# A change to a kernel

A Trainium2 kernel in raw Bass. Each change is traced through the code before it is run; then its result is given, and at the end why.

## The inputs

From the reference program:

~~~python
kernel_name = 'mk_rec_standalone_d1_rec_r8_6bdfae'
_drawn_inputs = setup_inputs
def setup_inputs(seed: int=0):
    np.random.seed(seed)
    _w = jnp.asarray
    def _rec_inputs():
        import jax
        import jax.numpy as jnp
        _rk = jax.random.key(seed)
        r_M = -0.00340659 + 1.00146 * jax.random.normal(jax.random.fold_in(_rk, 1), (512, 512), jnp.float32)
        r_mask = jax.random.bernoulli(jax.random.fold_in(_rk, 2), 0.8999, (1, 512, 6250))
        return (r_M, r_mask)
    r_M, r_mask = _rec_inputs()
    def _L0_rec_setup():
        import jax, jax.numpy as jnp
        import numpy as np
        HEADS = 8
        DIM_HEADS = 64
        LN_EPS = 1e-05
        def layer_norm(x):
            mu = jnp.mean(x, axis=-1, keepdims=True)
            var = jnp.var(x, axis=-1, keepdims=True)
            return (x - mu) / jnp.sqrt(var + LN_EPS)
        key = jax.random.key(seed)
        ks = jax.random.split(key, 12)
        e, n, M_dim, d = (256, 6250, 512, 256)
        inner = HEADS * DIM_HEADS
        s = lambda fan: 1.0 / np.sqrt(fan)
        return {'M': jax.random.normal(ks[0], (e, M_dim), jnp.float32), 'x': jax.random.normal(ks[1], (n, d), jnp.float32), 'mask': jax.random.bernoulli(ks[2], 0.9, (1, e, n)), 'Wq': jax.random.normal(ks[3], (inner, M_dim), jnp.float32) * s(M_dim), 'Wkv': jax.random.normal(ks[4], (2 * inner, d), jnp.float32) * s(d), 'bkv': jax.random.normal(ks[5], (2 * inner,), jnp.float32) * 0.01, 'Wo': jax.random.normal(ks[6], (M_dim, inner), jnp.float32) * s(inner), 'bo': jax.random.normal(ks[7], (M_dim,), jnp.float32) * 0.01, 'W1': jax.random.normal(ks[8], (4 * M_dim, M_dim), jnp.float32) * s(M_dim), 'b1': jax.random.normal(ks[9], (4 * M_dim,), jnp.float32) * 0.01, 'W2': jax.random.normal(ks[10], (M_dim, 4 * M_dim), jnp.float32) * s(4 * M_dim), 'b2': jax.random.normal(ks[11], (M_dim,), jnp.float32) * 0.01}
    _L0_rec_all = _L0_rec_setup()
    _L0_rec_in = {k: v for k, v in _L0_rec_all.items() if k in ('x', 'Wq', 'Wkv', 'bkv', 'Wo', 'bo', 'W1', 'b1', 'W2', 'b2')}
    del _L0_rec_all
    return {'r_M': r_M, 'r_mask': r_mask, 'L0_rec_x': _L0_rec_in['x'], 'L0_rec_Wq': _L0_rec_in['Wq'], 'L0_rec_Wkv': _L0_rec_in['Wkv'], 'L0_rec_bkv': _L0_rec_in['bkv'], 'L0_rec_Wo': _L0_rec_in['Wo'], 'L0_rec_bo': _L0_rec_in['bo'], 'L0_rec_W1': _L0_rec_in['W1'], 'L0_rec_b1': _L0_rec_in['b1'], 'L0_rec_W2': _L0_rec_in['W2'], 'L0_rec_b2': _L0_rec_in['b2']}
def setup_inputs(seed=0):
    import zlib
    import numpy as np
    out = dict(_drawn_inputs(seed))
    spreads = {}
    factors = {'L0_rec_bkv': 5.271, 'L0_rec_bo': 5.614, 'L0_rec_b1': 8.0, 'L0_rec_b2': 6.723}
    for name, (base, spread) in spreads.items():
        noise = np.random.default_rng([zlib.crc32(name.encode()), seed]).standard_normal(out[name].shape)
        drawn = base * np.exp(spread * noise) if base else spread * noise
        out[name] = jnp.asarray(drawn.astype(out[name].dtype))
    for name, factor in factors.items():
        out[name] = (out[name] * factor).astype(out[name].dtype)
    return out
~~~

## The kernel

This version passes the check below. Parts that the changes do not touch are left out, as marked.

~~~python
from contextlib import ExitStack
import concourse.bass as bass
from concourse import mybir
from concourse.alu_op_type import AluOpType as ALU
ACT = mybir.ActivationFunctionType
F32 = mybir.dt.float32
F32R = mybir.dt.float32r
BF16 = mybir.dt.bfloat16
U8 = mybir.dt.uint8
P = 128
E = 512
N = 6250
D = 256
DM = 512
INNER = 512
HEADS = 8
DH = 64
FF = 2048
QT = E // P
PAIRS = HEADS // 2
U = 2 * QT
KT = 7
CHUNK = KT * P
CHUNKS = -(-N // CHUNK)
NPAD = CHUNKS * CHUNK
HALF = CHUNK // 2
TV = 2 * KT
FT = FF // P
DC = D // P
MC = DM // P
KEYS_AT = 3
BIG = 2.0 ** 100
EPS = 1e-5
HALVES = [(half, to) for half in range(2) for to in range(2)]
SCALE = DH ** -0.5
TERMS = ((0, 0), (0, 1), (1, 0))
V_SLOTS = -(-KT // 2)
PRE = 2
ACT_COPIES = (0, 1, 2, 4, 6, 8, 10, 12, 13)
TP_USES = (TV + 1) // 3
BODY = PAIRS * U + V_SLOTS + PAIRS
def chunk_schedule(first, last):
    out = []
    def products(p, start, keys, ahead):
        done = start
        parts = [[("K", k, 0), ("H", k, 0), ("H", k, 1)] if i == 0 else [("L", k, 0), ("L", k, 1)]
                 for k in keys for i in range(2)]
        while ahead < 2:
            out.append(("T", p, ahead))
            ahead += 1
        if p + 1 < PAIRS:
            out.append(("E", p + 1, start - 1))
        for k in range(KT):
            while ahead < min(TV, 2 * k + 4):
                out.append(("T", p, ahead))
                ahead += 1
            out.extend([("W", p, 2 * k), ("W", p, 2 * k + 1)])
            if k == 1:
                out.append(("Z", p, 0))
            if p + 1 < PAIRS and done < U:
                for _ in range(2):
                    if done < U:
                        out.extend([("S", p + 1, done)])
                        if done > start:
                            out.append(("E", p + 1, done - 1))
                        done += 1
            elif k >= KEYS_AT:
                if p + 1 < PAIRS and k == (KEYS_AT + 1 if keys else KEYS_AT):
                    out.append(("E", p + 1, U - 1))
                for _ in range(len(keys)):
                    if parts:
                        out.extend(parts.pop(0))
        for part in parts:
            out.extend(part)
    def output(p):
        return [] if first and p < 0 else [("F", p, 0), ("A", p, 0)]
    for p in range(PAIRS):
        keys = (2, 3) if p == 0 else () if p == 1 or last else (PAIRS + p - 2,)
        copy = [] if first and p <= 1 else [("C", p - 2, 0)]
        if p == 1 and not first:
            out.extend([*copy, ("V", 0, 0), ("S", 1, 0), ("T", 0, 0),
                        ("V", 0, 1), *output(-1), ("S", 1, 1), ("E", 1, 0), ("T", 0, 1),
                        ("V", 0, 2), ("S", 1, 2), ("E", 1, 1), ("T", 0, 2), ("V", 0, 3), ("S", 1, 3), ("E", 1, 2)])
            if not last:
                out.append(("X", 0, 0))
            products(0, 4, keys, 3)
            continue
        if first and p == 0:
            for i in range(V_SLOTS):
                out.extend([("S", 0, i), ("V", 0, i)] + ([("E", 0, i - 1)] if i else []))
            for i, k in enumerate(keys):
                at = V_SLOTS + 2 * i
                out.extend([("S", 0, at), ("E", 0, at - 1), ("K", k, 0), ("S", 0, at + 1), ("E", 0, at),
                            ("H", k, 0), ("H", k, 1), ("L", k, 0), ("L", k, 1)])
            out.append(("E", 0, U - 1))
            continue
        out.extend([("S", p, 0), *copy, *output(p - 2), ("S", p, 1)])
        if first and p == 1:
            out.extend([("T", 0, 0), ("T", 0, 1), ("E", 1, 0), ("X", 0, 0)])
            products(0, 2, keys, 2)
        else:
            out.extend([("T", p - 1, 0), ("T", p - 1, 1), ("E", p, 0)])
            products(p - 1, 2, keys, 2)
    if last:
        tail = PAIRS - 1
# ... lines 106 to 109 left out
def build(nc, x, mask, mt, mn, wq, wk, wv, bk, bv, wo, bo, w1, b1, w2, b2, out):
    with ExitStack() as ctx:
        def sb(name, shape, dt, where=ctx):
            return where.enter_context(nc.sbuf_tensor(name, shape, dt))
        def psum(name, shape):
            return ctx.enter_context(nc.psum_tensor(name, shape, F32))
        def sem(name):
            return ctx.enter_context(nc.semaphore(name))
        slot = psum("slot", [P, 2, 2, 512])
        tp = psum("tp", [P, 3, 512])
        outT = psum("outT", [P, 512])
        ident = sb("ident", [P, P], F32)
        q2 = [sb("q2_hi", [P, HEADS, E], F32R), sb("q2_lo", [P, HEADS, E], F32R)]
        acc = sb("acc", [P, PAIRS, QT, P], F32)
        bk_sb = sb("bk_sb", [P, PAIRS], F32)
        bv_sb = sb("bv_sb", [P, PAIRS], F32)
        b1_sb = sb("b1_sb", [P, FT], F32)
# ... lines 127 to 136 left out
        wk2 = [sb("wk_hi", [P, DC, INNER], F32R, att), sb("wk_lo", [P, DC, INNER], F32R, att)]
        wv2 = [sb("wv_hi", [P, DC, INNER], F32R, att), sb("wv_lo", [P, DC, INNER], F32R, att)]
        x_raw = sb("x_raw", [P, DC, CHUNK], F32, att)
        x2 = [sb("x_hi", [P, DC, CHUNK], F32R, att), sb("x_lo", [P, DC, CHUNK], F32R, att)]
        kst = sb("kst", [P, HEADS, CHUNK], F32R, att)
# ... lines 142 to 177 left out
        x_in, mask_in, bk_in, bias_in = sem("x_in"), sem("mask_in"), sem("bk_in"), sem("bias_in")
# ... lines 179 to 181 left out
        zeroed, ident_ready = sem("zeroed"), sem("ident_ready")
        mt_hi, wq_hi, wk_hi, wv_hi = sem("mt_hi_s"), sem("wq_hi_s"), sem("wk_hi_s"), sem("wv_hi_s")
        mt_lo, wq_lo, wk_lo, wv_lo = sem("mt_lo_s"), sem("wq_lo_s"), sem("wk_lo_s"), sem("wv_lo_s")
        xhi_ready, xlo_ready = sem("xhi_ready"), sem("xlo_ready")
        filled = [sem("filled0"), sem("filled1")]
        drained = [sem("drained0"), sem("drained1")]
        q_filled = sem("q_filled")
        qhi_done, qlo_done, khi_done = sem("qhi_done"), sem("qlo_done"), sem("khi_done")
        q_placed = [sem(f"q_placed{p}") for p in range(PAIRS)]
        lower_ready = sem("lower_ready")
        exp_done = sem("exp_done")
        tp_filled = [sem(f"tp_filled{b}") for b in range(3)]
        tp_copied = [sem(f"tp_copied{b}") for b in range(3)]
# ... lines 195 to 208 left out
        down_done, z_ready = sem("down_done"), sem("z_ready")
        def in_register(eng, value):
            return value if isinstance(value, int) else eng.to_reg(value)
        def rows(half):
            return slice(DH * half, DH * half + DH)
        def x_taken(c):
            return c + 2
        def q_bank(p):
            return tp[:, p] if p < 3 else outT[:]
        def slot_use(c, i):
            g = PRE + i
            return g % 2, c * (BODY // 2) + g // 2
        def slot_plan(sched):
            plan, i = {}, 0
            for step in sched:
                if step[0] in "SVK":
                    plan[step] = i
                    i += 1
            return plan
        def pair_no(c, p):
            return c * PAIRS + p
        def tp_use(n, i):
            return i % 3, n * TP_USES + i // 3
        def chunks(eng, body):
            body(0, chunk_schedule(True, False))
            mid = chunk_schedule(False, False)
            with eng.Fori(1, CHUNKS - 1) as c:
                body(c, mid)
            body(CHUNKS - 1, chunk_schedule(False, True))
        def hidden_tiles(eng, body):
            for j in range(2):
                body(0, j)
            with eng.Fori(2, FT - 3, 2) as i:
                for j in range(2):
                    body(i, j)
            for j in range(2):
                body(FT - 2, j)
        def per_head(stat, p):
            v = stat[:, p, :].rearrange("p (h t) -> p t h", h=2)
            return v.unsqueeze(3).to_broadcast([P, QT, 2, DH])
        def head(p, h):
            start = P * (p % PAIRS) + DH * h
            return slice(start, start + DH)
        def by_head(t):
            return t.rearrange("p t (h d) -> p t h d", h=2)
        block = ctx.enter_context(nc.Block())
        @block.sync
        def _(sp):
            sp.dma_start(wk_raw[:], wk).then_inc(wk_in, 16)
            for b in range(2):
                cols = slice(b * HALF, b * HALF + HALF)
                sp.dma_start(x_raw[:, :, cols], x[0, :, :, cols]).then_inc(x0_in[b], 16)
            for i in range(2):
                part = slice(i * MC // 2, (i + 1) * MC // 2)
                sp.dma_start(mt_raw[:, part], mt[:, part]).then_inc(mt_in[i], 16)
                sp.dma_start(wq_raw[:, part], wq[:, part]).then_inc(wq_in[i], 16)
            sp.dma_start(bk_sb[:], bk).then_inc(bk_in, 16)
            sp.dma_start(mask_raw[:], mask[0]).then_inc(mask_in, 16)
            sp.dma_start(wv_raw[:], wv).then_inc(wv_in, 16)
            sp.dma_start(bv_sb[:], bv).then_inc(bias_in, 16)
            sp.dma_start(b1_sb[:], b1).then_inc(bias_in, 16)
            sp.dma_start(bo_sb[:], bo.to_broadcast([P, DM])).then_inc(bias_in, 16)
            sp.dma_start(b2_sb[:], b2.to_broadcast([P, DM])).then_inc(bias_in, 16)
            for p in range(PAIRS):
                for part, done in enumerate((qhi_done, qlo_done)):
                    sp.wait_ge(done, p + 1)
                    for half in range(2):
                        sp.dma_start(q2[part][rows(1 - half), 2 * p + half].bitcast(F32),
                                     q2[part][rows(half), 2 * p + half].bitcast(F32)).then_inc(q_placed[p], 16)
            with sp.Fori(1, CHUNKS) as c:
                taken, lowered = in_register(sp, x_taken(c - 1)), in_register(sp, c * QT)
                sp.wait_ge(wk_in, 16)
                sp.wait_ge(xhi_ready, taken)
                sp.wait_ge(xlo_ready, taken)
                sp.wait_ge(lower_ready, lowered)
                sp.dma_start(x_raw[:], x[bass.ds(c, 1)].rearrange("a p k n -> (a p) k n")).then_inc(x_in, 16)
                sp.dma_start(mask_raw[:], mask[bass.ds(c, 1)].rearrange("a p k n -> (a p) k n")).then_inc(mask_in, 16)
            sp.wait_ge(stats_kept, 2 * CHUNKS * PAIRS)
            sp.wait_ge(tp_copied[2], CHUNKS * PAIRS * TP_USES)
            sp.dma_start(wo_raw[:], wo).then_inc(wo_in, 16)
            sp.dma_start(m_res[:], mn).then_inc(mres_in, 16)
            for j in range(2):
                sp.dma_start(w1_raw[:, j], w1[j]).then_inc(w1_in[j], 16)
                sp.dma_start(w2_raw[:, j], w2[j]).then_inc(w2_in[j], 16)
            with sp.Fori(2, FT - 1, 2) as i:
                for j in range(2):
                    for taken in (w1hi, w1lo, w2hi, w2lo):
                        sp.wait_ge(taken, i - 1 + j)
                    sp.dma_start(w1_raw[:, j], w1[bass.ds(i + j, 1)].rearrange("a p k n -> (a p) k n")).then_inc(w1_in[j], 16)
                    sp.dma_start(w2_raw[:, j], w2[bass.ds(i + j, 1)].rearrange("a p n -> (a p) n")).then_inc(w2_in[j], 16)
            for t in range(QT):
                sp.wait_ge(z_ready, t + 1)
                sp.dma_start(out[t], norm[:, t]).then_inc(out_done, 16)
            sp.wait_ge(out_done, 16 * QT)
        @block.gpsimd
        def _(pool):
            nc.gpsimd.memset(ident[:], 0.0).then_inc(zeroed, 1)
            nc.gpsimd.memset(total[:], 0.0)
            nc.gpsimd.memset(acc[:], 0.0)
            nc.gpsimd.memset(negmax_old[:], 3e38).then_inc(zeroed, 1)
            pool.wait_ge(zeroed, 2)
            nc.gpsimd.affine_select(out=ident[:], in_=ident[:], compare_op=ALU.not_equal, fill=1.0, base=0,
                                    pattern=[[-1, P]], channel_multiplier=1).then_inc(ident_ready, 1)
            def lower_tile(t):
                nc.gpsimd.tensor_scalar(lower[:, t], mask_raw[:, t], -1.0, -BIG, ALU.add, ALU.mult).then_inc(lower_ready, 1)
            pool.wait_ge(mask_in, 16)
            for t in range(2):
                lower_tile(t)
            pool.wait_ge(wv_hi, 1)
            nc.gpsimd.tensor_tensor(wv2[1][:], wv_raw[:], wv2[0][:], ALU.subtract).then_inc(wv_lo, 1)
            for t in range(2, QT):
                lower_tile(t)
            def body(c, sched):
                plan = slot_plan(sched)
                if isinstance(c, int) and c == CHUNKS - 1:
                    pool.wait_ge(lower_ready, CHUNKS * QT)
                    nc.gpsimd.memset(lower[:, :, N - c * CHUNK:], 2 * BIG).then_inc(lower_ready, 1)
                for step in sched:
                    kind, p, i = step
                    if kind == "Z":
                        n, p = pair_no(c, p), p % PAIRS
                        pool.wait_ge(exp_done, n * U + U)
                        nc.gpsimd.tensor_tensor(drop[:, p], negmax[:, p], negmax_old[:, p], ALU.subtract).then_inc(drop_ready, 1)
                        read = in_register(pool, n + 1)
                        pool.wait_ge(zeroed, 2)
                        pool.wait_ge(drop_ready, read)
                        nc.gpsimd.tensor_copy(negmax_old[:, p], negmax[:, p]).then_inc(stats_kept, 1)
                        pool.wait_ge(alpha_ready, n + 1)
                        nc.gpsimd.tensor_tensor(total[:, p], total[:, p], alpha[:, p], ALU.mult).then_inc(total_scaled, 1)
                        pool.wait_ge(total_scaled, n + 1)
                        nc.gpsimd.tensor_tensor(total[:, p], total[:, p], psumrow[:, p], ALU.add).then_inc(stats_kept, 1)
                        if not isinstance(n, int) or n >= PAIRS:
                            pool.wait_ge(tp_copied[2], (n - PAIRS + 1) * TP_USES + 1)
                        nc.gpsimd.tensor_tensor(by_head(acc[:, p]), by_head(acc[:, p]), per_head(alpha, p), ALU.mult).then_inc(acc_scaled, 1)
                    if kind == "X":
                        j, before = slot_use(c, plan[("V", 0, V_SLOTS - 1)])
                        pool.wait_ge(filled[j], before + 1)
                        pool.wait_ge(xhi_ready, x_taken(c + 1))
                        nc.gpsimd.tensor_tensor(x2[1][:], x_raw[:], x2[0][:], ALU.subtract).then_inc(xlo_ready, 1)
                if not (isinstance(c, int) and c == CHUNKS - 1):
                    pool.wait_ge(mask_in, 16 * (c + 2))
                    for t in range(QT):
                        j, before = slot_use(c, plan[("S", PAIRS - 1, QT + t)])
                        read = in_register(pool, before + 1)
                        pool.wait_ge(zeroed, 2)
                        pool.wait_ge(drained[j], read)
                        lower_tile(t)
            chunks(pool, body)
            pool.wait_ge(wohi, 1)
            nc.gpsimd.tensor_tensor(wo2[1][:], wo_raw[:], wo2[0][:], ALU.subtract).then_inc(wolo, 1)
            pool.wait_ge(mres_in, 16)
            pool.wait_ge(bias_in, 16 * 4)
            nc.gpsimd.tensor_tensor(m_res[:], m_res[:], bo_sb[:].unsqueeze(1).to_broadcast([P, QT, DM]), ALU.add).then_inc(mres_ready, 1)
            def hidden_lo(i, j):
                pool.wait_ge(hidhi, i + j + 1)
                nc.gpsimd.tensor_tensor(hid2[1][:, j], hid[:, j], hid2[0][:, j], ALU.subtract).then_inc(hidlo, 1)
            def inv_deviation(t, before):
                pool.wait_ge(var_ready, before + t + 1)
                nc.gpsimd.tensor_scalar(var_eps[:, t:t + 1], meanvar[:, t, 1:2], EPS, None, ALU.add).then_inc(var_kept, 1)
                pool.wait_ge(var_kept, before + t + 1)
                nc.gpsimd.tensor_tensor(rstd[:, t:t + 1], var_eps[:, t:t + 1], minus_half[:], ALU.pow).then_inc(rstd_ready, 1)
            nc.gpsimd.memset(minus_half[:], -0.5).then_inc(half_ready, 1)
            pool.wait_ge(half_ready, 1)
            for t in range(QT):
                inv_deviation(t, 0)
            for t in range(QT):
                pool.wait_ge(m_ready, t + 1)
                nc.gpsimd.tensor_tensor(m_res[:, t], norm[:, t], b2_sb[:], ALU.add).then_inc(mres2, 1)
            hidden_tiles(pool, hidden_lo)
            for t in range(QT):
                inv_deviation(t, QT)
        @block.scalar
        def _(act):
            def keys_hi(p, j, half):
                nc.scalar.activation(kst[rows(half), 2 * p + half].rearrange("p (b n) -> p b n", b=2),
                                     slot[rows(half), j, :, :HALF], ACT.Identity, bias=bk_sb[rows(half), p:p + 1]).then_inc(khi_done, 1)
            act.wait_ge(wk_in, 16)
            nc.scalar.copy(wk2[0][:], wk_raw[:]).then_inc(wk_hi, 1)
            for b in range(2):
                cols = slice(b * HALF, b * HALF + HALF)
                act.wait_ge(x0_in[b], 16)
                nc.scalar.copy(x2[0][:, :, cols], x_raw[:, :, cols]).then_inc(xhi_ready, 1)
            for i in range(2):
                part = slice(i * MC // 2, (i + 1) * MC // 2)
                act.wait_ge(mt_in[i], 16)
                nc.scalar.copy(mt2[0][:, part], mt_raw[:, part]).then_inc(mt_hi, 1)
                act.wait_ge(wq_in[i], 16)
                nc.scalar.copy(wq2[0][:, part], wq_raw[:, part]).then_inc(wq_hi, 1)
            act.wait_ge(bk_in, 16)
            for p in range(2):
                act.wait_ge(filled[p], 1)
                for half in range(2):
                    keys_hi(p, p, half)
            for p in range(PAIRS):
                act.wait_ge(q_filled, p + 1)
                for half in range(2):
                    last = nc.scalar.activation(q2[0][rows(half), 2 * p + half], q_bank(p)[rows(half)], ACT.Identity, scale=-SCALE)
                last.then_inc(qhi_done, 1)
                if p == 0:
                    act.wait_ge(wv_in, 16)
                    nc.scalar.copy(wv2[0][:], wv_raw[:]).then_inc(wv_hi, 1)
            def body(c, sched):
                plan = slot_plan(sched)
                for step in sched:
                    kind, p, i = step
                    if kind == "E":
                        j, before = slot_use(c, plan[("S", p, i)])
                        act.wait_ge(drained[j], before + 1)
                        unit = prob[:, p % 2, i]
                        nc.scalar.activation(unit, unit, ACT.Exp, bias=negmax[:, p, i:i + 1], scale=-1.0,
                                             accum_out=psumrow[:, p, i:i + 1]).then_inc(exp_done, 1)
                    if kind == "V":
                        j, before = slot_use(c, plan[step])
                        n = min(2, KT - 2 * i)
                        act.wait_ge(filled[j], before + 1)
                        nc.scalar.copy(val[:, 2 * i:2 * i + n], slot[:, j, :n]).then_inc(drained[j], 1)
                    if kind == "H":
                        j, before = slot_use(c, plan[("K", p, 0)])
                        if i == 0:
                            act.wait_ge(filled[j], before + 1)
                        keys_hi(p % PAIRS, j, i)
                    if kind == "T" and i in ACT_COPIES:
                        n = pair_no(c, p) * TV + i
                        b, before = tp_use(pair_no(c, p), i)
                        act.wait_ge(tp_filled[b], before + 1)
                        if not isinstance(n, int) or n >= 4:
                            act.wait_ge(pv_done, n - 3)
                        nc.scalar.copy(pT[:, (p * TV + i) % 4], tp[:, b]).then_inc(tp_copied[b], 1)
                    if kind == "C":
                        n = pair_no(c, p)
                        act.wait_ge(pv_done, (n + 1) * TV)
                        if not isinstance(n, int) or n >= 1:
                            act.wait_ge(tp_filled[2], n * TP_USES)
                        nc.scalar.copy(outT_sb[:], outT[:]).then_inc(outT_copied, 1)
                    if kind == "Z":
                        act.wait_ge(drop_ready, pair_no(c, p) + 1)
                        nc.scalar.activation(alpha[:, p % PAIRS], drop[:, p % PAIRS], ACT.Exp).then_inc(alpha_ready, 1)
                    if kind == "X":
                        j, before = slot_use(c, plan[("V", 0, V_SLOTS - 1)])
                        act.wait_ge(filled[j], before + 1)
                        act.wait_ge(x_in, 16 * (c + 1))
                        nc.scalar.copy(x2[0][:], x_raw[:]).then_inc(xhi_ready, 1)
            chunks(act, body)
            act.wait_ge(wo_in, 16)
            nc.scalar.copy(wo2[0][:], wo_raw[:]).then_inc(wohi, 1)
            def up_weights_hi(n, j):
                act.wait_ge(w1_in[j], (n - j) * 8 + 16)
                nc.scalar.copy(w12[0][:, j], w1_raw[:, j]).then_inc(w1hi, 1)
            def down_weights_hi(n, j):
                act.wait_ge(w2_in[j], (n - j) * 8 + 16)
                nc.scalar.copy(w22[0][:, j], w2_raw[:, j]).then_inc(w2hi, 1)
            for p in range(PAIRS):
                act.wait_ge(aoT_filled, p + 1)
                nc.scalar.activation(ao2[0][:, p], tp[:, p % 2], ACT.Identity, bias=bv_sb[:, p:p + 1]).then_inc(aohi, 1)
            up_weights_hi(0, 0)
            up_weights_hi(1, 1)
            down_weights_hi(0, 0)
            for k in range(MC):
                act.wait_ge(mT_filled, k + 1)
                nc.scalar.copy(mT2[0][:, k], tp[:, k % 2]).then_inc(mThi, 1)
            def hidden_f32(i, j):
                n = i + j
                act.wait_ge(hid_filled, n + 1)
                if not isinstance(n, int) or n >= 2:
                    act.wait_ge(hidlo, n - 1)
                nc.scalar.activation(hid[:, j], tp[:, j], ACT.Relu, bias=b1_sb[:, bass.ds(n, 1)]).then_inc(hid_f32, 1)
                if not isinstance(n, int) or n + 2 < FT:
                    up_weights_hi(n + 2, j)
                if not isinstance(n, int) or n + 1 < FT:
                    if not isinstance(n, int) or n > 0:
                        act.wait_ge(down_done, n)
                    down_weights_hi(n + 1, 1 - j)
            hidden_tiles(act, hidden_f32)
        @block.vector
        def _(dve):
            def keys_lo(p, j, half):
                lo = nc.vector.scalar_tensor_tensor(
                    out=kst[rows(1 - half), 2 * p + half].rearrange("p (b n) -> p b n", b=2),
                    in0=slot[rows(half), j, :, :HALF], scalar=bk_sb[rows(half), p:p + 1],
                    in1=kst[rows(half), 2 * p + half].rearrange("p (b n) -> p b n", b=2), op0=ALU.add, op1=ALU.subtract)
                if half == 1:
                    lo.then_inc(drained[j], 1)
            dve.wait_ge(wk_hi, 1)
            nc.vector.tensor_tensor(wk2[1][:], wk_raw[:], wk2[0][:], ALU.subtract).then_inc(wk_lo, 1)
            for b in range(2):
                cols = slice(b * HALF, b * HALF + HALF)
                dve.wait_ge(xhi_ready, b + 1)
                nc.vector.tensor_tensor(x2[1][:, :, cols], x_raw[:, :, cols], x2[0][:, :, cols], ALU.subtract).then_inc(xlo_ready, 1)
            for i in range(2):
                part = slice(i * MC // 2, (i + 1) * MC // 2)
                dve.wait_ge(mt_hi, i + 1)
                nc.vector.tensor_tensor(mt2[1][:, part], mt_raw[:, part], mt2[0][:, part], ALU.subtract).then_inc(mt_lo, 1)
                dve.wait_ge(wq_hi, i + 1)
                nc.vector.tensor_tensor(wq2[1][:, part], wq_raw[:, part], wq2[0][:, part], ALU.subtract).then_inc(wq_lo, 1)
            dve.wait_ge(bk_in, 16)
            for p in range(2):
                dve.wait_ge(khi_done, 2 * p + 2)
                for half in range(2):
                    keys_lo(p, p, half)
            for p in range(PAIRS):
                dve.wait_ge(qhi_done, p + 1)
                for half in range(2):
                    last = nc.vector.scalar_tensor_tensor(out=q2[1][rows(half), 2 * p + half], in0=q_bank(p)[rows(half)],
                                                          scalar=-SCALE, in1=q2[0][rows(half), 2 * p + half],
                                                          op0=ALU.mult, op1=ALU.subtract)
                last.then_inc(qlo_done, 1)
            dve.wait_ge(zeroed, 2)
            def body(c, sched):
                plan = slot_plan(sched)
                for step in sched:
                    kind, p, i = step
                    if kind == "S":
                        j, before = slot_use(c, plan[step])
                        t = i % QT
                        final = isinstance(c, int) and c == CHUNKS - 1
                        written = in_register(dve, before + 1)
                        masks = taken = None
                        if p == 0 and (i == 0 if final else i < QT):
                            masks = in_register(dve, CHUNKS * QT + 1 if final else c * QT + t + 1)
                        if i == 0 and (not isinstance(c, int) or c > 0):
                            taken = in_register(dve, 2 * (pair_no(c, p) - PAIRS + 1))
                        dve.wait_ge(zeroed, 2)
                        if masks is not None:
                            dve.wait_ge(lower_ready, masks)
                        if taken is not None:
                            dve.wait_ge(stats_kept, taken)
                        dve.wait_ge(filled[j], written)
                        nc.vector.tensor_tensor_reduce(
                            out=prob[:, p % 2, i].rearrange("p (b n) -> p b n", b=2),
                            in0=slot[:, j, :, :HALF], in1=lower[:, t].rearrange("p (b n) -> p b n", b=2),
                            scale=1.0, scalar=negmax_old[:, p, i:i + 1], op0=ALU.add, op1=ALU.min,
                            accum_out=negmax[:, p, i:i + 1]).then_inc(drained[j], 1)
                    if kind == "L":
                        j, before = slot_use(c, plan[("K", p, 0)])
                        dve.wait_ge(khi_done, 2 * (c * PAIRS + p) + 2)
                        keys_lo(p % PAIRS, j, i)
                    if kind == "T" and i not in ACT_COPIES:
                        n = pair_no(c, p) * TV + i
                        b, before = tp_use(pair_no(c, p), i)
                        dve.wait_ge(tp_filled[b], before + 1)
                        if not isinstance(n, int) or n >= 4:
                            dve.wait_ge(pv_done, n - 3)
                        nc.vector.tensor_copy(pT[:, (p * TV + i) % 4], tp[:, b]).then_inc(tp_copied[b], 1)
                    if kind == "A":
                        n = pair_no(c, p)
                        b, before = tp_use(n, TV)
                        dve.wait_ge(acc_scaled, n + 1)
                        dve.wait_ge(tp_filled[b], before + 1)
                        own = acc[:, p % PAIRS].rearrange("p t n -> p (t n)")
                        nc.vector.tensor_tensor(own, own, tp[:, b], ALU.add).then_inc(tp_copied[b], 1)
            chunks(dve, body)
            dve.wait_ge(stats_kept, 2 * CHUNKS * PAIRS)
# ... lines 561 to 569 left out
            def layer_norm(t, src, count):
                nc.vector.tensor_tensor(norm[:, t], src, m_res[:, t], ALU.add).then_inc(ln_step, 1)
                dve.wait_ge(ln_step, count + 1)
                nc.vector.bn_stats(stats[:, t], norm[:, t]).then_inc(ln_step, 1)
                dve.wait_ge(ln_step, count + 2)
                nc.vector.bn_aggr(meanvar[:, t], stats[:, t]).then_inc(var_ready, 1)
            def layer_scale(t, before, done):
                dve.wait_ge(rstd_ready, before + t + 1)
                nc.vector.tensor_scalar(norm[:, t], norm[:, t], meanvar[:, t, 0:1], rstd[:, t:t + 1],
                                        ALU.subtract, ALU.mult).then_inc(done, 1)
            def up_weights_lo(n, j):
                dve.wait_ge(w1hi, n + 1)
                nc.vector.tensor_tensor(w12[1][:, j], w1_raw[:, j], w12[0][:, j], ALU.subtract).then_inc(w1lo, 1)
            def down_weights_lo(n, j):
                dve.wait_ge(w2hi, n + 1)
                nc.vector.tensor_tensor(w22[1][:, j], w2_raw[:, j], w22[0][:, j], ALU.subtract).then_inc(w2lo, 1)
# ... lines 586 to 595 left out
            for k in range(MC):
                dve.wait_ge(mThi, k + 1)
                nc.vector.tensor_tensor(mT2[1][:, k], tp[:, k % 2], mT2[0][:, k], ALU.subtract).then_inc(mTlo, 1)
            def hidden_hi(i, j):
                n = i + j
                dve.wait_ge(hid_f32, n + 1)
                nc.vector.tensor_copy(hid2[0][:, j], hid[:, j]).then_inc(hidhi, 1)
                if not isinstance(n, int) or n + 2 < FT:
                    up_weights_lo(n + 2, j)
                if not isinstance(n, int) or n + 1 < FT:
                    down_weights_lo(n + 1, 1 - j)
# ... lines 607 to 615 left out
        def _(pe):
            def products(dst, stationary, moving, terms):
                for n, (a, b, k) in enumerate(terms):
                    last = nc.tensor.matmul(dst, stationary(a, k), moving(b, k), start=(n == 0), stop=(n == len(terms) - 1))
                return last
            def split(width):
                return [(a, b, k) for a, b in TERMS for k in range(width)]
            def keys_half(p, j, b):
                return products(slot[:, j, b, :HALF], lambda a, k: wk2[a][:, k, P * p:P * p + P],
                                lambda m, k: x2[m][:, k, b * HALF:b * HALF + HALF], split(DC))
            pe.wait_ge(wk_hi, 1)
            pe.wait_ge(wk_lo, 1)
            for b in range(2):
                pe.wait_ge(xhi_ready, b + 1)
                pe.wait_ge(xlo_ready, b + 1)
                for p in range(2):
                    last = keys_half(p, p, b)
                    if b == 1:
                        last.then_inc(filled[p], 1)
            for i in range(2):
                pe.wait_ge(mt_hi, i + 1)
                pe.wait_ge(wq_hi, i + 1)
                pe.wait_ge(mt_lo, i + 1)
                pe.wait_ge(wq_lo, i + 1)
            for p in range(PAIRS):
                products(q_bank(p), lambda a, k: wq2[a][:, k, P * p:P * p + P],
                         lambda b, k: mt2[b][:, k], split(MC)).then_inc(q_filled, 1)
            pe.wait_ge(wv_hi, 1)
            pe.wait_ge(wv_lo, 1)
            pe.wait_ge(ident_ready, 1)
            def body(c, sched):
                plan = slot_plan(sched)
                for step in sched:
                    kind, p, i = step
                    if step in plan:
                        j, before = slot_use(c, plan[step])
                        pe.wait_ge(drained[j], before)
                    if kind == "S":
                        h, t = 2 * p + i // QT, i % QT
                        if isinstance(c, int) and c == 0 and i == 0:
                            pe.wait_ge(q_placed[p], 16 * 4)
                        for part in range(2):
                            for b in range(2):
                                last = nc.tensor.matmul(slot[:, j, b, :HALF], q2[part][:, h, P * t:P * t + P],
                                                        kst[:, h, b * HALF:b * HALF + HALF], start=(part == 0), stop=(part == 1))
                        last.then_inc(filled[j], 1)
                    if kind == "V":
                        for n in range(min(2, KT - 2 * i)):
                            kt = 2 * i + n
                            last = products(slot[:, j, n], lambda a, k: x2[a][:, k, P * kt:P * kt + P],
                                            lambda m, k: wv2[m][:, k], split(DC))
                        last.then_inc(filled[j], 1)
                    if kind == "K":
                        if p == PAIRS:
                            pe.wait_ge(xhi_ready, x_taken(c + 1))
                            pe.wait_ge(xlo_ready, x_taken(c + 1))
                        for b in range(2):
                            last = keys_half(p % PAIRS, j, b)
                        last.then_inc(filled[j], 1)
                    if kind == "T":
                        kt, h = i // 2, i % 2
                        if i == 0 and isinstance(c, int) and c == 0 and p == 0:
                            pe.wait_ge(qlo_done, PAIRS)
                        if kt == 0:
                            pe.wait_ge(exp_done, pair_no(c, p) * U + QT * (h + 1))
                        b, before = tp_use(pair_no(c, p), i)
                        if not isinstance(before, int) or before > 0:
                            pe.wait_ge(tp_copied[b], before)
                        for t in range(QT):
                            last = nc.tensor.transpose(tp[:, b, P * t:P * t + P],
                                                       prob[:, p % 2, QT * h + t, P * kt:P * kt + P], ident[:])
                        last.then_inc(tp_filled[b], 1)
                    if kind == "W":
                        kt, h = i // 2, i % 2
                        if i == 0:
                            if p == 0:
                                for v in (V_SLOTS - 2, V_SLOTS - 1):
                                    vj, v_before = slot_use(c, plan[("V", 0, v)])
                                    pe.wait_ge(drained[vj], v_before + 1)
                            if not isinstance(c, int) or pair_no(c, p) > 0:
                                pe.wait_ge(outT_copied, pair_no(c, p))
# ... lines 697 to 729 left out
            def up(n, j):
                pe.wait_ge(w1lo, n + 1)
                if not isinstance(n, int) or n >= 2:
                    pe.wait_ge(hid_f32, n - 1)
                products(tp[:, j], lambda a, k: w12[a][:, j, k], lambda b, k: mT2[b][:, k], split(MC)).then_inc(hid_filled, 1)
            def down(n, j, first, last_one):
                pe.wait_ge(w2lo, n + 1)
                pe.wait_ge(hidlo, n + 1)
                for t in range(QT):
                    for i, (a, b) in enumerate(TERMS):
                        last = nc.tensor.matmul(slot[:, t // 2, t % 2], hid2[a][:, j, P * t:P * t + P], w22[b][:, j],
                                                start=first and i == 0, stop=last_one and i == len(TERMS) - 1)
                last.then_inc(down_done, 1)
# ... lines 743 to 761 left out
    def rows(w, k):
        return w.T.reshape(k, P, -1).transpose(1, 0, 2)
# ... lines 764 to 780 left out
def kernel(**inputs):
    import numpy as np
    import concourse.bacc as bacc
    from concourse.bass_utils import run_bass_kernel_spmd
    arrays = {f"in_{k}": np.ascontiguousarray(v) for k, v in layouts({k: np.asarray(v) for k, v in inputs.items()}).items()}
    nc = bacc.Bacc("TRN2", target_bir_lowering=False, num_devices=1)
    aps = {k[3:]: nc.dram_tensor(k, v.shape, mybir.dt.from_np(v.dtype), kind="ExternalInput").ap() for k, v in arrays.items()}
    out = nc.dram_tensor("out_z", (QT, P, DM), F32, kind="ExternalOutput").ap()
    build(nc, **aps, out=out)
    r = run_bass_kernel_spmd(nc, [arrays], core_ids=[0])
    return r.results[0]["out_z"].reshape(E, DM)
~~~

## The check

Each version is built for the chip and then run in the instruction-level simulator with its race detector on. The run must end, and the outputs must be finite and agree with the reference within bounds. A version can fail by a data race, a semaphore race, a deadlock, NaN or inf, wrong values, a read of memory that it has not written, or a refusal by the build. The simulator fills memory that was never written with NaN and refuses most reads of bytes that still belong to an earlier tile. The race detector takes semaphore waits and drains, with what follows from them, as order. Queue order serves between TensorE's matmuls and transposes, except in the row-tile case below; on another engine it does not order a compute instruction's write after an earlier compute instruction's read, whatever the distance. It also counts as data races, when nothing orders them, two engines on one PSUM bank and 32-partition quadrant, reads included; two matmuls from different row tiles of one tiling mode into one bank and quadrant; and two Pool instructions in which different Q7 cores both read or both write the same 16 partitions, the cores being counted from each operand's start partition. A wait on an engine's compute instruction covers its earlier compute instructions. Most reads of SBUF or PSUM bytes last written under another tensor's name are refused, padding included.

## Change 1, to the kernel above

~~~diff
--- before.py
+++ after.py
@@ -57,6 +57,8 @@
             out.extend([("W", p, 2 * k), ("W", p, 2 * k + 1)])
             if k == 1:
                 out.append(("Z", p, 0))
+                if p == 0 and not last:
+                    out.append(("X", 0, 0))
             if p + 1 < PAIRS and done < U:
                 for _ in range(2):
                     if done < U:
@@ -65,7 +67,7 @@
                             out.append(("E", p + 1, done - 1))
                         done += 1
             elif k >= KEYS_AT:
-                if p + 1 < PAIRS and k == (KEYS_AT + 1 if keys else KEYS_AT):
+                if p + 1 < PAIRS and k == KEYS_AT:
                     out.append(("E", p + 1, U - 1))
                 for _ in range(len(keys)):
                     if parts:
@@ -81,22 +83,19 @@
             out.extend([*copy, ("V", 0, 0), ("S", 1, 0), ("T", 0, 0),
                         ("V", 0, 1), *output(-1), ("S", 1, 1), ("E", 1, 0), ("T", 0, 1),
                         ("V", 0, 2), ("S", 1, 2), ("E", 1, 1), ("T", 0, 2), ("V", 0, 3), ("S", 1, 3), ("E", 1, 2)])
-            if not last:
-                out.append(("X", 0, 0))
             products(0, 4, keys, 3)
             continue
         if first and p == 0:
-            for i in range(V_SLOTS):
-                out.extend([("S", 0, i), ("V", 0, i)] + ([("E", 0, i - 1)] if i else []))
-            for i, k in enumerate(keys):
-                at = V_SLOTS + 2 * i
-                out.extend([("S", 0, at), ("E", 0, at - 1), ("K", k, 0), ("S", 0, at + 1), ("E", 0, at),
-                            ("H", k, 0), ("H", k, 1), ("L", k, 0), ("L", k, 1)])
+            for i in range(U):
+                out.extend([("S", 0, i)] + ([("V", 0, i)] if i < V_SLOTS else []) + ([("E", 0, i - 1)] if i else []))
+                if i in (1, 3):
+                    k = keys[i // 2]
+                    out.extend([("K", k, 0), ("H", k, 0), ("H", k, 1), ("L", k, 0), ("L", k, 1)])
             out.append(("E", 0, U - 1))
             continue
         out.extend([("S", p, 0), *copy, *output(p - 2), ("S", p, 1)])
         if first and p == 1:
-            out.extend([("T", 0, 0), ("T", 0, 1), ("E", 1, 0), ("X", 0, 0)])
+            out.extend([("T", 0, 0), ("T", 0, 1), ("E", 1, 0)])
             products(0, 2, keys, 2)
         else:
             out.extend([("T", p - 1, 0), ("T", p - 1, 1), ("E", p, 0)])
@@ -116,8 +115,9 @@
         def sem(name):
             return ctx.enter_context(nc.semaphore(name))
         slot = psum("slot", [P, 2, 2, 512])
-        tp = psum("tp", [P, 3, 512])
-        outT = psum("outT", [P, 512])
+        tail = psum("tail", [P, 4, 512])
+        tp = tail[:, :3]
+        outT = tail[:, 3]
         ident = sb("ident", [P, P], F32)
         q2 = [sb("q2_hi", [P, HEADS, E], F32R), sb("q2_lo", [P, HEADS, E], F32R)]
         acc = sb("acc", [P, PAIRS, QT, P], F32)
@@ -185,7 +185,7 @@
         xhi_ready, xlo_ready = sem("xhi_ready"), sem("xlo_ready")
         filled = [sem("filled0"), sem("filled1")]
         drained = [sem("drained0"), sem("drained1")]
-        q_filled = sem("q_filled")
+        q_filled, early_filled, early_placed = sem("q_filled"), sem("early_filled"), sem("early_placed")
         qhi_done, qlo_done, khi_done = sem("qhi_done"), sem("qlo_done"), sem("khi_done")
         q_placed = [sem(f"q_placed{p}") for p in range(PAIRS)]
         lower_ready = sem("lower_ready")
@@ -214,14 +214,18 @@
         def x_taken(c):
             return c + 2
         def q_bank(p):
-            return tp[:, p] if p < 3 else outT[:]
+            return tail[:, p]
+        def early(c, p):
+            return isinstance(c, int) and c == 0 and 2 <= p < PAIRS
+        def key_banks(c, p, j):
+            return tail[:, 2 * p - PAIRS:2 * p - PAIRS + 2, :HALF] if early(c, p) else slot[:, j, :, :HALF]
         def slot_use(c, i):
-            g = PRE + i
+            g = PRE + i if isinstance(c, int) and c == 0 else i
             return g % 2, c * (BODY // 2) + g // 2
-        def slot_plan(sched):
+        def slot_plan(c, sched):
             plan, i = {}, 0
             for step in sched:
-                if step[0] in "SVK":
+                if step[0] in "SV" or step[0] == "K" and not early(c, step[1]):
                     plan[step] = i
                     i += 1
             return plan
@@ -319,7 +323,7 @@
             for t in range(2, QT):
                 lower_tile(t)
             def body(c, sched):
-                plan = slot_plan(sched)
+                plan = slot_plan(c, sched)
                 if isinstance(c, int) and c == CHUNKS - 1:
                     pool.wait_ge(lower_ready, CHUNKS * QT)
                     nc.gpsimd.memset(lower[:, :, N - c * CHUNK:], 2 * BIG).then_inc(lower_ready, 1)
@@ -342,8 +346,12 @@
                         nc.gpsimd.tensor_tensor(by_head(acc[:, p]), by_head(acc[:, p]), per_head(alpha, p), ALU.mult).then_inc(acc_scaled, 1)
                     if kind == "X":
                         j, before = slot_use(c, plan[("V", 0, V_SLOTS - 1)])
-                        pool.wait_ge(filled[j], before + 1)
-                        pool.wait_ge(xhi_ready, x_taken(c + 1))
+                        read, loaded, taken = [in_register(pool, v) for v in (before + 1, 16 * (c + 1), x_taken(c + 1))]
+                        pool.wait_ge(zeroed, 2)
+                        pool.wait_ge(filled[j], read)
+                        pool.wait_ge(x_in, loaded)
+                        nc.gpsimd.tensor_copy(x2[0][:], x_raw[:]).then_inc(xhi_ready, 1)
+                        pool.wait_ge(xhi_ready, taken)
                         nc.gpsimd.tensor_tensor(x2[1][:], x_raw[:], x2[0][:], ALU.subtract).then_inc(xlo_ready, 1)
                 if not (isinstance(c, int) and c == CHUNKS - 1):
                     pool.wait_ge(mask_in, 16 * (c + 2))
@@ -379,9 +387,9 @@
                 inv_deviation(t, QT)
         @block.scalar
         def _(act):
-            def keys_hi(p, j, half):
+            def keys_hi(p, banks, half):
                 nc.scalar.activation(kst[rows(half), 2 * p + half].rearrange("p (b n) -> p b n", b=2),
-                                     slot[rows(half), j, :, :HALF], ACT.Identity, bias=bk_sb[rows(half), p:p + 1]).then_inc(khi_done, 1)
+                                     banks[rows(half)], ACT.Identity, bias=bk_sb[rows(half), p:p + 1]).then_inc(khi_done, 1)
             act.wait_ge(wk_in, 16)
             nc.scalar.copy(wk2[0][:], wk_raw[:]).then_inc(wk_hi, 1)
             for b in range(2):
@@ -398,7 +406,7 @@
             for p in range(2):
                 act.wait_ge(filled[p], 1)
                 for half in range(2):
-                    keys_hi(p, p, half)
+                    keys_hi(p, key_banks(None, p, p), half)
             for p in range(PAIRS):
                 act.wait_ge(q_filled, p + 1)
                 for half in range(2):
@@ -408,7 +416,7 @@
                     act.wait_ge(wv_in, 16)
                     nc.scalar.copy(wv2[0][:], wv_raw[:]).then_inc(wv_hi, 1)
             def body(c, sched):
-                plan = slot_plan(sched)
+                plan = slot_plan(c, sched)
                 for step in sched:
                     kind, p, i = step
                     if kind == "E":
@@ -423,10 +431,14 @@
                         act.wait_ge(filled[j], before + 1)
                         nc.scalar.copy(val[:, 2 * i:2 * i + n], slot[:, j, :n]).then_inc(drained[j], 1)
                     if kind == "H":
-                        j, before = slot_use(c, plan[("K", p, 0)])
-                        if i == 0:
-                            act.wait_ge(filled[j], before + 1)
-                        keys_hi(p % PAIRS, j, i)
+                        j = None
+                        if early(c, p):
+                            act.wait_ge(early_filled, p - 1)
+                        else:
+                            j, before = slot_use(c, plan[("K", p, 0)])
+                            if i == 0:
+                                act.wait_ge(filled[j], before + 1)
+                        keys_hi(p % PAIRS, key_banks(c, p, j), i)
                     if kind == "T" and i in ACT_COPIES:
                         n = pair_no(c, p) * TV + i
                         b, before = tp_use(pair_no(c, p), i)
@@ -443,11 +455,6 @@
                     if kind == "Z":
                         act.wait_ge(drop_ready, pair_no(c, p) + 1)
                         nc.scalar.activation(alpha[:, p % PAIRS], drop[:, p % PAIRS], ACT.Exp).then_inc(alpha_ready, 1)
-                    if kind == "X":
-                        j, before = slot_use(c, plan[("V", 0, V_SLOTS - 1)])
-                        act.wait_ge(filled[j], before + 1)
-                        act.wait_ge(x_in, 16 * (c + 1))
-                        nc.scalar.copy(x2[0][:], x_raw[:]).then_inc(xhi_ready, 1)
             chunks(act, body)
             act.wait_ge(wo_in, 16)
             nc.scalar.copy(wo2[0][:], wo_raw[:]).then_inc(wohi, 1)
@@ -481,13 +488,13 @@
             hidden_tiles(act, hidden_f32)
         @block.vector
         def _(dve):
-            def keys_lo(p, j, half):
+            def keys_lo(p, banks, half, done):
                 lo = nc.vector.scalar_tensor_tensor(
                     out=kst[rows(1 - half), 2 * p + half].rearrange("p (b n) -> p b n", b=2),
-                    in0=slot[rows(half), j, :, :HALF], scalar=bk_sb[rows(half), p:p + 1],
+                    in0=banks[rows(half)], scalar=bk_sb[rows(half), p:p + 1],
                     in1=kst[rows(half), 2 * p + half].rearrange("p (b n) -> p b n", b=2), op0=ALU.add, op1=ALU.subtract)
                 if half == 1:
-                    lo.then_inc(drained[j], 1)
+                    lo.then_inc(done, 1)
             dve.wait_ge(wk_hi, 1)
             nc.vector.tensor_tensor(wk2[1][:], wk_raw[:], wk2[0][:], ALU.subtract).then_inc(wk_lo, 1)
             for b in range(2):
@@ -504,7 +511,7 @@
             for p in range(2):
                 dve.wait_ge(khi_done, 2 * p + 2)
                 for half in range(2):
-                    keys_lo(p, p, half)
+                    keys_lo(p, key_banks(None, p, p), half, drained[p])
             for p in range(PAIRS):
                 dve.wait_ge(qhi_done, p + 1)
                 for half in range(2):
@@ -514,7 +521,7 @@
                 last.then_inc(qlo_done, 1)
             dve.wait_ge(zeroed, 2)
             def body(c, sched):
-                plan = slot_plan(sched)
+                plan = slot_plan(c, sched)
                 for step in sched:
                     kind, p, i = step
                     if kind == "S":
@@ -539,9 +546,9 @@
                             scale=1.0, scalar=negmax_old[:, p, i:i + 1], op0=ALU.add, op1=ALU.min,
                             accum_out=negmax[:, p, i:i + 1]).then_inc(drained[j], 1)
                     if kind == "L":
-                        j, before = slot_use(c, plan[("K", p, 0)])
+                        j = None if early(c, p) else slot_use(c, plan[("K", p, 0)])[0]
                         dve.wait_ge(khi_done, 2 * (c * PAIRS + p) + 2)
-                        keys_lo(p % PAIRS, j, i)
+                        keys_lo(p % PAIRS, key_banks(c, p, j), i, early_placed if early(c, p) else drained[j])
                     if kind == "T" and i not in ACT_COPIES:
                         n = pair_no(c, p) * TV + i
                         b, before = tp_use(pair_no(c, p), i)
@@ -620,8 +627,8 @@
                 return last
             def split(width):
                 return [(a, b, k) for a, b in TERMS for k in range(width)]
-            def keys_half(p, j, b):
-                return products(slot[:, j, b, :HALF], lambda a, k: wk2[a][:, k, P * p:P * p + P],
+            def keys_half(p, banks, b):
+                return products(banks[:, b], lambda a, k: wk2[a][:, k, P * p:P * p + P],
                                 lambda m, k: x2[m][:, k, b * HALF:b * HALF + HALF], split(DC))
             pe.wait_ge(wk_hi, 1)
             pe.wait_ge(wk_lo, 1)
@@ -629,7 +636,7 @@
                 pe.wait_ge(xhi_ready, b + 1)
                 pe.wait_ge(xlo_ready, b + 1)
                 for p in range(2):
-                    last = keys_half(p, p, b)
+                    last = keys_half(p, key_banks(None, p, p), b)
                     if b == 1:
                         last.then_inc(filled[p], 1)
             for i in range(2):
@@ -644,9 +651,10 @@
             pe.wait_ge(wv_lo, 1)
             pe.wait_ge(ident_ready, 1)
             def body(c, sched):
-                plan = slot_plan(sched)
+                plan = slot_plan(c, sched)
                 for step in sched:
                     kind, p, i = step
+                    j = None
                     if step in plan:
                         j, before = slot_use(c, plan[step])
                         pe.wait_ge(drained[j], before)
@@ -669,13 +677,15 @@
                         if p == PAIRS:
                             pe.wait_ge(xhi_ready, x_taken(c + 1))
                             pe.wait_ge(xlo_ready, x_taken(c + 1))
+                        if early(c, p):
+                            pe.wait_ge(qlo_done, 2 * (p - 1))
                         for b in range(2):
-                            last = keys_half(p % PAIRS, j, b)
-                        last.then_inc(filled[j], 1)
+                            last = keys_half(p % PAIRS, key_banks(c, p, j), b)
+                        last.then_inc(early_filled if early(c, p) else filled[j], 1)
                     if kind == "T":
                         kt, h = i // 2, i % 2
                         if i == 0 and isinstance(c, int) and c == 0 and p == 0:
-                            pe.wait_ge(qlo_done, PAIRS)
+                            pe.wait_ge(early_placed, 2)
                         if kt == 0:
                             pe.wait_ge(exp_done, pair_no(c, p) * U + QT * (h + 1))
                         b, before = tp_use(pair_no(c, p), i)
~~~

### Trace

1. The hunks in order.
   - `chunk_schedule`: X moves into `products(0, ...)` after Z. `E(p+1, U-1)` is always at k=3. The chunk 0 opening is reordered so that K2 and K3 follow i=1 and i=3.
   - PSUM: `tp` (3 banks) and `outT` (1 bank) become slices of one 4-bank `tail`.
   - Semaphores: `early_filled` and `early_placed` are added.
   - Helpers: `q_bank`, `early`, `key_banks`, `slot_use` and `slot_plan` change. K2 and K3 of chunk 0 leave the slot rotation and use `tail`.
   - Pool: X now also copies `x_raw` into `x2[0]`. ACT loses its X.
   - ACT, DVE and PE: the key helpers take banks. PE waits on `qlo_done` before an early K and on `early_placed` before the first T.

2. Slot counts. Chunk 0 has 32 S, 4 V, K4 and K5, which is 38 uses. With `PRE + i`, g runs 2..39, and the prelude holds g=0 and 1, so each slot has 20 uses. Chunk 1 starts with g=0, j=0, before=20. Middle chunks have 32+4+4 = 40 uses, which equals BODY. The last chunk (c=6) starts at before=120 and has 32+4+2 = 38 uses, ending at 139 per slot. Every chunk boundary matches.

3. Does a final count now disagree? The old total was 2 + 6·40 + 38 = 280, or 140 per slot; the new one is 139. A wait for `drained` at 140 in the tail would hang. The tail lines are partly left out, and no printed line has such a wait. The tail does not need one for order either: the last slot users are S(3,0..7), and PE's last T steps wait on `exp_done`, which follows their `drained`. This remains a small risk.

4. Early key banks. For p=2, `tail[:, 0:2, :HALF]`; for p=3, `tail[:, 2:4, :HALF]`. These held the query products. PE waits `qlo_done` for 2 and then 4. DVE increments it after reading bank p, and DVE had waited `qhi_done`, so the ACT read is covered too. While K2 writes banks 0 and 1, ACT and DVE can only be on query banks 2 and 3 or on `slot`. The Trainium skill's PSUM page counts collisions per bank and quadrant, and these banks differ.

5. Early K consumers. ACT waits `early_filled` at `p - 1`, 1 for p=2 and 2 for p=3. `khi_done` is 4 from the prelude, then 5,6 and 7,8; DVE waits 2p+2, so 6 and 8. ACT has therefore finished both halves before DVE reads the same banks. `done` is incremented on half 1 only, giving `early_placed` 1 and then 2.

6. Reuse of `tail`. PE waits `early_placed` for 2 at T(0,0), before any transpose into banks 0..2 and before the first W into bank 3. That wait covers both early L steps and, through `khi_done`, ACT's reads. Dropping `qlo_done` for PAIRS loses nothing, since K3 waited for 4.

7. Who orders S(2,*) and S(3,*) after their keys are in `kst`? In chunk 0 K2's and K3's own slot uses no longer do. In chunk 0 T(0,0) precedes every S(2,*), and its `early_placed` wait supplies the order. S(0,*) follows `drained[0]` ≥ 1, and S(1,*) follows V(0,0), which waits `drained[1]` ≥ 1.

8. The chunk 0 order by hand: S0 (g2), V0 (g3), S1 (g4), V1 (g5), E0, K2 H H L L, S2 (g6), V2 (g7), E1, S3 (g8), V3 (g9), E2, K3 H H L L, S4 (g10), E3, S5 (g11), and so on up to E7. `exp_done` rises in E order. ACT at H2 waits for PE's K2, which waits only on prelude work and earlier slots. DVE at L2 waits for H2, which follows E0 and so S0's drain. No cycle appears.

9. X and the readers of `x2`. Pool waits `filled[j]` of V(0,3), but K3 is issued after V3 in chunk 0 and also reads `x2`. Can Pool overwrite `x2[0]` under K3? Z(0) stands just before X on Pool, with `pool.wait_ge(exp_done, n * U + U)`, here 8. The eighth exp follows S(0,7)'s DVE drain, which follows its PE fill, issued after K3. A wait on PE's S(0,7) covers K3, so the write is ordered. In middle chunks K2 and K3 precede the V steps, so `filled` is enough.

10. Pool's own hazards in X. The copy writes `x2[0]`, which Pool's previous subtract read. The load that raised `x_in` was issued after SP waited `xlo_ready` at `x_taken(c-1)` for its own c, so that subtract is complete. The read of `x2[0]` after the copy has its own `xhi_ready` wait: c=0 gives 3, from two prelude increments plus this one. `x_in` is 16 in chunk 0 and 16(c+1) later. SP reloads `x_raw` only after both ready semaphores, so both Pool reads are covered.

11. Can X on Pool deadlock? X at c needs V(0,3), earlier in the PE order, and `x_in`, whose load needs `lower_ready` at (c+1)·4. Those tiles were made at the end of chunk c-1, or in the prelude for c=0. K4 waits X and comes in loop p=2. ACT's Z(1) waits for Pool's Z(1), which follows X, and X depends on neither.

12. E moved to k=3. With start 2 all S are issued by k=2, with start 4 by k=1. Thus E(p+1,7) still follows S(p+1,7) and E6, and appears once. K's slot wait concerns the use two earlier, already drained by DVE.

13. Operands. PSUM stays 4 + 4 banks. `banks[rows(half)]` is [64,2,448] and `banks[:, b]` is [128,448], one bank per matmul. Slices of `tail` keep a single name, so no read crosses names. Pool's copy is SBUF to SBUF, with no PSUM operand. It writes an F32R tile as Pool's existing subtracts do. Does it round like ACT's copy? The Trainium skill does not say. The residual is computed from whatever was stored, which corrects ordinary rounding; an unrounded raw move would be the danger.

14. Weighing. No certain fault was found. The riskiest access is Pool's write of `x2[0]` against K3 in chunk 0, closed by Z(0)'s `exp_done` wait of 8. Residual risks are an unseen wait for the old slot total, Pool's rounding into F32R, and use of `tp` or `outT` as plain slices in the left-out lines. The forecast is that the version passes.

Verdict before the run: it passes the check (chance of passing: 80 in 100).

### Result

The version passed the check.

## Why change 1 passed

A near version failed with a data race:

~~~text
RaceCondition: Single-core race (core 0)
READ(kst) without proper synchronization with prior op WRITE(kst) which is DVE instruction #57, but this READ is only synchronized with DVE instructions through #56.
Prior Instruction I-1540 : DVE TensorScalarPtr wait:S[khi_done]>=6 out=[dt.float32r@kst_set+462336:[[7168, 64], [1, 896]]] in=[dt.float32@slot_set:[[2048, 64], [512, 2], [1, 448]], dt.float32@bk_sb_set+2:[[4, 64], [1, 1]], dt.float32r@kst_set+3584:[[7168, 64], [1, 896]]] op0=AluOpType.add reverse0=False op1=AluOpType.subtract reverse1=False apply_transpose=False is_tensor_scalar_addr=False is_scalar_tensor_tensor=True is_tensor_tensor_scan=False negate_second_output=False 
[cut]
~~~

From that version to this one (the hunks that bear on the fault; 19 others are left out):

~~~diff
--- before.py
+++ after.py
@@ -76,8 +78,5 @@
         return [] if first and p < 0 else [("F", p, 0), ("A", p, 0)]
     for p in range(PAIRS):
-        if first:
-            keys = ((), (2,), (3, PAIRS), (PAIRS + 1,))[p]
-        else:
-            keys = (2, 3) if p == 0 else () if p == 1 or last else (PAIRS + p - 2,)
+        keys = (2, 3) if p == 0 else () if p == 1 or last else (PAIRS + p - 2,)
         copy = [] if first and p <= 1 else [("C", p - 2, 0)]
         if p == 1 and not first:
@@ -92,9 +89,12 @@
             for i in range(U):
                 out.extend([("S", 0, i)] + ([("V", 0, i)] if i < V_SLOTS else []) + ([("E", 0, i - 1)] if i else []))
+                if i in (1, 3):
+                    k = keys[i // 2]
+                    out.extend([("K", k, 0), ("H", k, 0), ("H", k, 1), ("L", k, 0), ("L", k, 1)])
             out.append(("E", 0, U - 1))
             continue
         out.extend([("S", p, 0), *copy, *output(p - 2), ("S", p, 1)])
         if first and p == 1:
-            out.extend([("T", 0, 0), ("T", 0, 1), ("E", 1, 0), ("X", 0, 0)])
+            out.extend([("T", 0, 0), ("T", 0, 1), ("E", 1, 0)])
             products(0, 2, keys, 2)
         else:
@@ -539,7 +547,7 @@
                             accum_out=negmax[:, p, i:i + 1]).then_inc(drained[j], 1)
                     if kind == "L":
-                        j, before = slot_use(c, plan[("K", p, 0)])
+                        j = None if early(c, p) else slot_use(c, plan[("K", p, 0)])[0]
                         dve.wait_ge(khi_done, 2 * (c * PAIRS + p) + 2)
-                        keys_lo(p % PAIRS, j, i)
+                        keys_lo(p % PAIRS, key_banks(c, p, j), i, early_placed if early(c, p) else drained[j])
                     if kind == "T" and i not in ACT_COPIES:
                         n = pair_no(c, p) * TV + i
@@ -669,11 +678,13 @@
                             pe.wait_ge(xhi_ready, x_taken(c + 1))
                             pe.wait_ge(xlo_ready, x_taken(c + 1))
+                        if early(c, p):
+                            pe.wait_ge(qlo_done, 2 * (p - 1))
                         for b in range(2):
-                            last = keys_half(p % PAIRS, j, b)
-                        last.then_inc(filled[j], 1)
+                            last = keys_half(p % PAIRS, key_banks(c, p, j), b)
+                        last.then_inc(early_filled if early(c, p) else filled[j], 1)
                     if kind == "T":
                         kt, h = i // 2, i % 2
                         if i == 0 and isinstance(c, int) and c == 0 and p == 0:
-                            pe.wait_ge(qlo_done, PAIRS)
+                            pe.wait_ge(early_placed, 2)
                         if kt == 0:
                             pe.wait_ge(exp_done, pair_no(c, p) * U + QT * (h + 1))
~~~

The weak place is the read of pair 2's keys in chunk 0. `keys_lo` increments its semaphore only on half 1. Apart from `q_placed`, which covers the queries and not the keys, `S(2,*)` otherwise waits only on its own slot's previous use.

In the near version, `keys = ((), (2,), (3, PAIRS), (PAIRS + 1,))[p]` put K2 in `products(0, 2, keys, 2)`. K2 was the last slot use there, and L2 followed at k=4, after T(0,11), the last transpose that DVE copies. `S(2,0)` then took the other slot, whose wait covers only `S(1,7)`.

The message names the write: wait `khi_done` >= 6, and offset 462336 = 64·7168 + 3584. That is partition 64, head 4, so L(2,0). The reader is likely PE's matmul for `S(2,0)`; the message does not name it. "through #56" fits T(0,11)'s copy, also likely.

Here K2 and K3 stand in the opening block of chunk 0. L2 and L3 increment `early_placed`, and PE runs `pe.wait_ge(early_placed, 2)` at T(0,0), before every `S(2,*)` and `S(3,*)`.

In the kernel before the change, K2 and K3 sat in the p=0 opening, and later waits on their slots' `drained` gave the order. The deciding rule, from the check and the message, is that a reader on another engine needs a wait covering the writing instruction.

The trace in hindsight. Step 7 decided it: it asked who orders `S(2,*)` after its keys and closed with the `early_placed` wait, exactly the order the near version lacked. Recounted: 38 slot uses in chunk 0, 20 per slot; 139 per slot at the end against 140 before; `khi_done` 6 and 8; Pool's X waits for `xhi_ready` 3 in chunk 0. Steps 3 and 13 left doubts over unprinted tail lines and over Pool's copy into an F32R tile. The pass settles both for the simulator: no hang on an old total, values within bounds. Pool's rounding on the chip is not run.

To carry over. When key production moves in a slot rotation, check that the first matmul reading those keys has a wait covering the last DVE write of them. A wait on the other slot's previous use does not cover it when DVE drained that use before that write.
